# A change to a kernel

A Trainium2 kernel in raw Bass. Each change is traced through the code before it is run; then its result is given, and at the end why.

## The inputs

From the reference program:

~~~python
kernel_name = 'mk_adaln_d2_jaxref_r8_d7b011'
~~~

The reference program's inputs, by name, type and shape:

~~~text
L0_attn_x: float32 [4, 512, 256]
L0_attn_qkv_w: float32 [256, 6144]
L0_attn_qkv_b: float32 [6144]
L0_attn_out_w: float32 [2048, 256]
L0_attn_out_b: float32 [256]
L0_ffn_amp_w: float32 [256, 256]
L0_ffn_amp_b: float32 [256]
L0_ffn_ph_w: float32 [256, 256]
L0_ffn_ph_b: float32 [256]
L0_ffn_ent_w: float32 [2, 256, 1024]
L0_ffn_ent_b: float32 [2, 1024]
L0_ffn_ent_pw: float32 [2, 1024, 256]
L0_ffn_ent_pb: float32 [2, 256]
L0_ffn_path_w: float32 [2, 2, 256, 256]
L0_ffn_path_b: float32 [2, 2, 256]
L0_ffn_phase: float32 [2, 2, 256]
L0_ffn_ln3_g: float32 [2, 256]
L0_ffn_ln3_b: float32 [2, 256]
L0_ffn_ln4_g: float32 [2, 256]
L0_ffn_ln4_b: float32 [2, 256]
L0_c: float32 [4, 256]
L0_wmod: float32 [256, 1536]
L1_attn_w_qkv: float32 [768, 256]
L1_attn_b_qkv: float32 [768]
L1_attn_w_out: float32 [256, 256]
L1_attn_b_out: float32 [256]
L1_ffn_lut: float32 [16]
L1_ffn_gate_idx: int32 [688, 256]
L1_ffn_up_idx: int32 [688, 256]
L1_ffn_down_idx: int32 [256, 688]
L1_c: float32 [4, 256]
L1_wmod: float32 [256, 1536]
~~~

## The kernel

This version passes the check below. Parts that the changes do not touch are left out, as marked.

~~~python
import concourse.bass as bass
from concourse import mybir
F32 = mybir.dt.float32
F16 = mybir.dt.float16
I32 = mybir.dt.int32
ALU = mybir.AluOpType
ACT = mybir.ActivationFunctionType
AX = mybir.AxisListType
ds = bass.ds
P = 128
B, S, D = 4, 512, 256
KT = D // P
TB = S // P
NT = B * TB
H = 16
HD = 128
QKW, VW = 2 * H * HD, H * HD
LE, PWN, EW = 2, 2, 1024
EC = EW // P
# ... lines 20 to 25 left out
WS = 16.0
PS = 16.0
MASKED = 1e30
VALUE_UNITS = B * H
NSTEP = B * H
CHUNK = 1024
C_QKVB = 0
C_AMPB = C_QKVB + 3 * H
C_PHB = C_AMPB + KT
C_LN = C_PHB + KT
C_B1 = C_LN + 4 * LE * KT
C_ENTB = C_B1 + 3 * KT
NCOL = C_ENTB + LE * EC
R_OUTB, R_ENTPB, R_PATHB, R_PHASE, R_LN4G, R_LN4B, R_BOUT = 0, 1, 3, 7, 11, 12, 13
NROW = 14
QTILES = (3, 2, 0, 1)
# ... lines 42 to 48 stand in the diff
        self.n = 0
    def sem(self, name):
        self.n += 1
        return self.nc.alloc_semaphore(name)
    def sb(self, name, shape, dt):
        return self.nc.alloc_sbuf_tensor(name, shape, dt)
    def at(self, name, shape, dt, offset):
        return self.nc.alloc_sbuf_tensor_at(name, shape, dt, offset=offset)
def wait_apart(e, sem, value, passed):
    e.wait_ge(sem, value)
    if not isinstance(value, int):
        e.sem_inc(passed, 1)
def split3(pe, out, pairs, **kw):
    terms = []
    for (ah, al), (bh, bl) in pairs:
        terms += [(ah, bh), (ah, bl), (al, bh)]
    for i, (a, b) in enumerate(terms):
        ins = pe.matmul(out, a, b, start=(i == 0), stop=(i == len(terms) - 1), **kw)
    return ins
def build(nc, A, upto=9):
    k = Kit(nc)
    base = nc.sbuf_base + 31 & ~31
    slab = nc.alloc_sbuf_tensor("slab", [P, (nc.sbuf_usable_end - base) // 4 - 24], F32)
    base = base
    cur = [base]
    def place(name, shape, dt, at=None):
# ... lines 75 to 78 left out
        if at is None:
            at = cur[0]
            cur[0] = (at + n + 31) & ~31
        assert at + n <= nc.sbuf_usable_end, (name, at + n)
        t = k.at(name, shape, dt, at)
        return t, at, at + ((n + 31) & ~31)
    def new(name, shape, dt):
        return place(name, shape, dt)[0]
    def region(nbytes):
        at = cur[0]
        cur[0] = (at + nbytes + 31) & ~31
        return at
    x = new("x", [P, NT, D], F32)
    hT_hi = new("hT_hi", [P, KT, B * S], F16)
    hT_lo = new("hT_lo", [P, KT, B * S], F16)
    cols = new("cols", [P, NCOL], F32)
    modT = new("modT", [P, 2, 12, B], F32)
    ident = new("ident", [P, P], F32)
    zero16 = new("zero16", [P, S], F16)
    ones16 = new("ones16", [1, P], F16)
    mhalf = new("mhalf", [P, NT], F32)
    stats = new("stats", [P, NT, 6], F32)
    mean = new("mean", [P, NT], F32)
    half_var = new("half_var", [P, 4, NT], F32)
    vareps = new("vareps", [P, NT], F32)
# ... lines 104 to 110 stand in the diff
        p = [start]
        def f(name, shape, dt):
            t, _, p[0] = place(name, shape, dt, p[0])
            return t
        f.pos = p
        return f
    big0 = layout(BIG)
# ... lines 118 to 121 left out
    wo_hi = big0("wo_hi", [P, H, D], F16)
    wo_lo = big0("wo_lo", [P, H, D], F16)
# ... lines 124 to 130 left out
    stg = layout(STAGE)
    NSTAGE = 4
    stage = [stg(f"stage{i}", [P, KT * CHUNK], F32) for i in range(NSTAGE)]
    wk0 = layout(WORK)
    q_hi = wk0("q_hi", [P, S], F16)
# ... lines 136 to 152 stand in the diff
    wmod = wkm("wmod", [P, 2, KT, 6 * D], F32)
    cT = wkm("cT", [P, 2 * KT * B], F32)
    sil = wkm("sil", [P, 2 * KT * B], F32)
    sig = wkm("sig", [P, 2 * KT * B], F32)
    gcol = wkm("gcol", [P, 2 * 2 * B * KT], F32)
    gsgn = wkm("gsgn", [P, 2 * 2 * B * KT], F32)
    grow = wkm("grow", [2 * 2 * B * KT, P], F32)
    assert wkm.pos[0] <= end
    bank = [nc.alloc_psum_tensor(f"bank{i}", [P, 512], F32) for i in range(8)]
    gate_rows = nc.dram_tensor("gate_rows", [2 * 2 * B * KT, P], F32, kind="Internal").ap()
    SA, CA, GA, SB, CB, GB = (KT * i for i in range(6))
    s_passed = k.sem("waits_passed")
    def load_gate(sp, layer, which, sem):
        r0 = (layer * 2 + which) * B * KT
        src = gate_rows[r0:r0 + B * KT, :].rearrange("r d -> (r d)")
        return sp.dma_start(gate[:], bass.AP(tensor=src.tensor, offset=src.offset, ap=[[0, P], [1, B * D]])
# ... lines 169 to 180 left out
    def combine_stats(v, sem, b, done, eps):
# ... lines 182 to 185 left out
        v.tensor_tensor(dif, even_mean, odd_mean, ALU.subtract).then_inc(sem, 1)
        v.tensor_tensor(tot, even_mean, odd_mean, ALU.add).then_inc(sem, 1)
        v.scalar_tensor_tensor(m2, even_m2, D * eps, odd_m2, ALU.add, ALU.add).then_inc(sem, 1)
# ... lines 189 to 192 left out
        return v.scalar_tensor_tensor(vareps[:, tiles], m2, 1.0 / D, dd, ALU.mult, ALU.add)
    def ln_vector(v, s, xn, src, eps, tile_ready=None):
        with v.Fori(0, B) as b:
            for t in range(TB):
                if tile_ready is not None:
                    tile_ready(v, b, t)
                v.bn_stats(stats[:, b * TB + t, :], src(b, t)).then_inc(s.stats, 1)
            v.wait_ge(s.stats, b * TB + TB)
            combine_stats(v, s.aggr, b, 5 * b, eps).then_inc(s.vareps, 1)
        with v.Fori(0, B) as b:
            v.wait_ge(s.rstd, b + 1)
            for t in range(TB):
                v.tensor_scalar(xn[:, b * TB + t, :], src(b, t), mean[:, ds(b * TB + t, 1)],
                                rstd[:, ds(b * TB + t, 1)], ALU.subtract, ALU.mult).then_inc(s.xn, 1)
# ... lines 207 to 211 left out
    def ln_turn(pe, s, xn, step=0):
        for b in range(B):
            for c in range(KT):
                for t in range(TB):
                    if c == 0:
                        pe.wait_ge(s.xn, b * TB + t + 1)
                    ins = pe.transpose(bank[2 * b + c][:, t * P:(t + 1) * P],
                                       xn[:, b * TB + t, c * P:(c + 1) * P], ident[:, :])
                ins.then_inc(s.turned, 1)
    def ln_modulate(v, s, tmp, scale, bias):
        for b in range(B):
            for c in range(KT):
                v.wait_ge(s.turned, b * KT + c + 1)
                v.tensor_scalar(tmp[:, c, b * S:(b + 1) * S], bank[2 * b + c][:, :], scale(b, c), bias(b, c),
                                ALU.mult, ALU.add).then_inc(s.tmp, 1)
    def parts_hi(act, s, tmp):
        with act.Fori(0, B) as b:
            for c in range(KT):
                act.wait_ge(s.tmp, b * KT + c + 1)
                act.activation(hT_hi[:, c, ds(b * S, S)], tmp[:, c, ds(b * S, S)], ACT.Copy).then_inc(s.hi, 1)
    def parts_lo(g, s, tmp):
        with g.Fori(0, B) as b:
            for c in range(KT):
                g.wait_ge(s.hi, b * KT + c + 1)
                g.tensor_tensor(hT_lo[:, c, ds(b * S, S)], tmp[:, c, ds(b * S, S)],
                                hT_hi[:, c, ds(b * S, S)], ALU.subtract).then_inc(s.lo, 1)
    s_x, s_cols, s_c, s_wmod = (k.sem(n) for n in ("x_in", "cols_in", "c_in", "wmod_in"))
    s_slp = k.sem("slopes_in")
# ... lines 240 to 256 left out
    with nc.Block() as block:
        @block.sync
        def _(sp):
# ... lines 260 to 263 left out
            sp.dma_start(slopes[:], A["slopes"]).then_inc(s_slp, 16)
# ... lines 265 to 276 left out
        def _(g):
            g.memset(ident[:], 0.0).then_inc(s_const, 1)
# ... lines 279 to 287 left out
        def _(act):
            act.preload_act_table(ACT.Exp)
            act.wait_ge(s_c, 16)
            act.activation(sig[:], cT[:], ACT.Exp, scale=-1.0).then_inc(s_sig, 1)
            for i, (src, c, hi, lo, sign) in enumerate(chunks):
                act.wait_ge(s_stage[i % NSTAGE], 16 * (i // NSTAGE + 1))
                act.activation(chunk_view(hi, c), stage_view(i, hi), ACT.Copy, scale=sign * WS).then_inc(s_whi, 1)
# ... lines 295 to 298 left out
        def _(pe):
            pe.wait_ge(s_sil, 1)
            pe.wait_ge(s_wmod, 16)
            for layer in range(2):
                for j in range(12):
                    for c in range(KT):
                        ins = pe.matmul(bank[layer][:, j * B:(j + 1) * B],
# ... lines 306 to 308 left out
                ins.then_inc(s_modp, 1)
            pe.wait_ge(s_gcol, 1)
            pe.wait_ge(s_const, 5)
            pe.transpose(bank[2][0:32, 0:P], gcol[:, :], ident[:, :]).then_inc(s_gturn, 1)
# ... lines 313 to 316 left out
        def _(v):
            v.wait_ge(s_sig, 1)
            v.tensor_scalar(sig[:], sig[:], 1.0, None, ALU.add).then_inc(s_sig, 1)
            v.wait_ge(s_sig, 2)
            v.reciprocal(sig[:], sig[:]).then_inc(s_sig, 1)
# ... lines 322 to 328 left out
            for layer in range(2):
                for n, j in enumerate((GA, GB)):
# ... lines 331 to 333 left out
                for j in (CA, CB):
                    v.tensor_scalar(modT[:, layer, j:j + KT, :], modT[:, layer, j:j + KT, :], 1.0, None,
                                    ALU.add).then_inc(s_mod, 1)
# ... lines 337 to 339 left out
            v.scalar_tensor_tensor(gcol[:], gsgn[:], -1.0, gcol[:], ALU.add, ALU.mult).then_inc(s_mod, 1)
# ... lines 341 to 343 left out
            v.scalar_tensor_tensor(gcol[:], gsgn[:], -1.0, gcol[:], ALU.add, ALU.mult).then_inc(s_gcol, 1)
# ... lines 345 to 351 left out
            for i, (src, c, hi, lo, sign) in enumerate(chunks):
                v.wait_ge(s_whi, i + 1)
                v.scalar_tensor_tensor(chunk_view(lo, c), stage_view(i, hi), sign * WS, chunk_view(hi, c),
                                       ALU.mult, ALU.subtract).then_inc(s_wlo, 1)
    if upto == 0:
        s_dbg = k.sem("dbg")
        with nc.Block() as block:
            @block.sync
            def _(sp):
                sp.dma_start(A["dbg16"].rearrange("p (a n) -> p a n", a=4)[:, 0:2, :], hT_hi[:]).then_inc(s_dbg, 16)
                sp.dma_start(A["dbg16"].rearrange("p (a n) -> p a n", a=4)[:, 2:4, :], hT_lo[:]).then_inc(s_dbg, 16)
                sp.dma_start(A["out"], x[:]).then_inc(s_dbg, 16)
                sp.dma_start(A["dbg"], gate[:]).then_inc(s_dbg, 16)
# ... lines 365 to 370 stand in the diff
    gob = st1("gob", [P, B, D], F32)
    osum = st1("osum", [P, TB, D], F32)
    s_rows, s_bcol, s_dist, s_gob = (k.sem(n) for n in ("outb_in", "bias_cols", "dist", "gate_bias"))
    (s_vmm, s_vhi, s_vlo, s_qmm, s_qhi, s_qlo, s_kmm, s_khi, s_klo) = (
        k.sem(n) for n in ("v_mm", "v_hi_done", "v_lo_done", "q_mm", "q_hi_done", "q_lo_done", "k_mm",
                           "k_hi_done", "k_lo_done"))
    (s_alibi, s_scored, s_masked, s_exp, s_inv, s_norm, s_turned, s_pthi, s_ptlo) = (
# ... lines 378 to 381 left out
    def walk(step):
        def group(eng_n, b, g, r, kind):
            n = eng_n + r
            nxt_b, nxt_h = b, 4 * g + r + 1
            if r == 3 and kind in ("values", "last_loop"):
                nxt_b, nxt_h = (4 * b + g + 1) // 4, (4 * g + 4) % 16
            prev_h = 4 * g + r - 1
            values = None
            if kind == "values":
                values = (b + 1, g - 1)
            elif kind == "boundary":
                values = (b, 3)
                if r == 0:
                    prev_h = H - 1
            step(n, r % 2, nxt_b=nxt_b, nxt_h=nxt_h, prev_h=prev_h, values=values, tt=r,
                 boundary=(kind == "boundary" and r == 0), out_first=(kind == "boundary" and r == 1),
                 b=b, no_values=(kind == "last_loop"))
        return group
    def run_steps(e, step):
        group = walk(step)
        for r in range(4):
            if r == 0:
                step(0, 0, nxt_b=0, nxt_h=1, prev_h=None, values=(0, 3), tt=0, boundary=False,
                     out_first=False, b=0, no_values=False)
            else:
                step(r, r % 2, nxt_b=0, nxt_h=r + 1, prev_h=r - 1, values=(0, 3), tt=r, boundary=False,
                     out_first=(r == 1), b=0, no_values=False)
        with e.Fori(0, B - 1) as b:
            with e.Fori(1, 4) as g:
                for r in range(4):
                    group(16 * b + 4 * g, b, g, r, "values")
# ... lines 413 to 417 left out
        for r in range(4):
            n = NSTEP - 4 + r
            step(n, r % 2, nxt_b=(B - 1 if r < 3 else None), nxt_h=13 + r, prev_h=11 + r, values=None, tt=r,
                 boundary=False, out_first=False, b=B - 1, no_values=True)
        step(NSTEP, 0, nxt_b=None, nxt_h=None, prev_h=H - 1, values=None, tt=0, boundary=True,
             out_first=False, b=B, no_values=True, last=True)
    def gate_pair():
        return gate[:].rearrange("p (b d) -> p b d", b=B)
    with nc.Block() as block:
# ... lines 427 to 432 left out
        def _(g):
            g.iota(dist[:], pattern=[[-1, S]], base=S - P, channel_multiplier=1,
                   allow_small_or_imprecise_dtypes=True).then_inc(s_dist, 1)
            g.wait_ge(s_dist, 1)
            g.affine_select(out=dist[:], in_=dist[:], pattern=[[-1, S]], compare_op=ALU.is_ge, fill=MASKED,
# ... lines 438 to 461 stand in the diff
                        xt = x[:, TB * (b - 1) + t, :]
                        if t == 0:
                            g.wait_ge(s_gob, B)
                        g.tensor_tensor(xt, xt, gob[:, b - 1, :], ALU.add).then_inc(s_xadd, 1)
                    g.wait_ge(s_oread, 2 * b)
                    wait_apart(g, s_xadd, 5 * (b - 1) + TB, s_passed)
                    g.tensor_tensor(xb, xb, osum[:], ALU.add).then_inc(s_xadd, 1)
            run_steps(g, step)
        @block.scalar
        def _(act):
            act.preload_act_table(ACT.Exp)
            act.wait_ge(s_bcol, 3)
            def value_parts(tt, g, u):
                act.wait_ge(s_vmm, u + 1)
                return lambda bk: act.activation(v_hi[:, tt, ds(g * 512, 512)], bk[:, :], ACT.Copy
                                                 ).then_inc(s_vhi, 1)
            for tt in range(4):
                value_parts(tt, 0, tt)(pr[tt % 2])
# ... lines 480 to 513 stand in the diff
            v.tensor_scalar(bcol[:, 0:H], cols[:, C_QKVB:C_QKVB + H], -WS, None, ALU.mult).then_inc(s_bcol, 1)
            v.tensor_scalar(bcol[:, H:2 * H], cols[:, C_QKVB + H:C_QKVB + 2 * H], WS, None, ALU.mult
                            ).then_inc(s_bcol, 1)
            v.tensor_scalar(bcol[:, 2 * H:3 * H], cols[:, C_QKVB + 2 * H:C_QKVB + 3 * H], WS * PS, None,
                            ALU.mult).then_inc(s_bcol, 1)
            v.wait_ge(s_bcol, 3)
            def value_lo(tt, g, u, bk):
                v.wait_ge(s_vhi, u + 1)
                v.tensor_tensor(v_lo[:, tt, ds(g * 512, 512)], bk[:, :], v_hi[:, tt, ds(g * 512, 512)],
                                ALU.subtract).then_inc(s_vlo, 1)
            for tt in range(4):
                value_lo(tt, 0, tt, pr[tt % 2])
# ... lines 526 to 572 stand in the diff
                        v.wait_ge(s_xadd, 5 * b - 4)
                        v.scalar_tensor_tensor(osum[:, 2 * i:2 * i + 2, :],
                                               oa[i][:, :].rearrange("p (t d) -> p t d", t=2),
# ... lines 576 to 583 stand in the diff
            def project(out, hi, lo, col, b):
                return split3(pe, out, [((hi[:, c, ds(col, P)], lo[:, c, ds(col, P)]),
                                         (hT_hi[:, c, ds(b * S, S)], hT_lo[:, c, ds(b * S, S)]))
                                        for c in range(KT)])
            def values_of(b, tt, g, bk):
                tok = b * S + tt * P
                return split3(pe, bk[:, :], [((hT_hi[:, c, ds(tok, P)], hT_lo[:, c, ds(tok, P)]),
                                              (wv_hi[:, c, ds(g * 512, 512)], wv_lo[:, c, ds(g * 512, 512)]))
                                             for c in range(KT)]).then_inc(s_vmm, 1)
            for tt in range(4):
                if tt >= 2:
                    pe.wait_ge(s_vlo, tt - 1)
                values_of(0, tt, 0, pr[tt % 2])
            with pe.Fori(1, 3) as g:
                for tt in range(4):
                    pe.wait_ge(s_vlo, 4 * g + tt - 1)
                    values_of(0, tt, g, pr[tt % 2])
            pe.wait_ge(s_vlo, 12)
# ... lines 602 to 617 stand in the diff
                    pe.wait_ge(s_qlo, n + 1)
# ... lines 619 to 634 stand in the diff
                        o, w = JOFF[j], (TB - j) * P
# ... lines 636 to 652 stand in the diff
                    for t in range(TB):
                        for i, (ch, wh) in enumerate(((ctx_hi, wo_hi), (ctx_hi, wo_lo), (ctx_lo, wo_hi))):
                            ins = pe.matmul(oa[t // 2][:, (t % 2) * D:(t % 2 + 1) * D], ch[:, t * P:(t + 1) * P],
# ... lines 656 to 671 stand in the diff
        with nc.Block() as block:
            @block.sync
            def _(sp):
                sp.dma_start(A["out"], x[:]).then_inc(s_dbg, 16)
                sp.wait_ge(s_dbg, 16)
# ... lines 677 to 695 left out
    wk2 = layout(WORK)
# ... lines 697 to 701 left out
    assert b2.pos[0] <= WORK and wk2.pos[0] <= end, (b2.pos[0] - WORK, wk2.pos[0] - end)
# ... lines 703 to 712 left out
    with nc.Block() as block:
# ... lines 714 to 729 left out
        def _(act):
            act.preload_act_table(ACT.Sigmoid)
            act.wait_ge(s_amph, 16)
            act.activation(amph_hi[:], amph[:], ACT.Copy, scale=WS).then_inc(s_ahi, 1)
# ... lines 734 to 747 left out
            act.activation(turnm[:], turnm[:], ACT.Sin, scale=-TWO_PI).then_inc(s_ph, 1)
            for st in (1, 3, 0, 2):
                i = (1, 3, 0, 2).index(st)
                act.wait_ge(s_wp, i + 1)
                act.activation(wst_hi[:, st, :, :], wst[:], ACT.Copy, scale=WS).then_inc(s_whi2, 1)
        @block.tensor
        def _(pe):
# ... lines 755 to 769 left out
            for l in range(LE):
                for dt in range(KT):
                    for kc in range(EC):
                        ins = pe.matmul(bank[4 * l + dt][:, 0:D], entwT[:, l, kc, dt * P:(dt + 1) * P],
                                        entpw[:, l, kc, :], start=(kc == 0), stop=(kc == EC - 1))
                for kc in range(EC):
                    ins = pe.matmul(bank[4 * l + 2][0:1, 0:D], cols[:, C_ENTB + l * EC + kc:C_ENTB + l * EC + kc + 1],
                                    entpw[:, l, kc, :], start=(kc == 0), stop=(kc == EC - 1))
                ins.then_inc(s_wmm, 1)
        @block.vector
        def _(v):
            ln_vector(v, ln1, xn, lambda b, t: x[:, b * TB + t, :], EPS)
            v.wait_ge(s_ahi, 1)
            v.scalar_tensor_tensor(amph_lo[:].rearrange("p a k d -> p (a k d)"),
                                   amph[:].rearrange("p a k d -> p (a k d)"), WS,
                                   amph_hi[:].rearrange("p a k d -> p (a k d)"),
                                   ALU.mult, ALU.subtract).then_inc(s_alo, 1)
# ... lines 787 to 792 left out
            v.tensor_scalar(ph, ph, 1.0 / 6.283185307179586, 0.125, ALU.mult, ALU.add).then_inc(s_mod2, 1)
            v.wait_ge(s_mod2, 1)
            v.tensor_scalar(turnm[:], ph, ROUND, None, ALU.add).then_inc(s_ph, 1)
# ... lines 796 to 814 left out
            def finish(i, st):
# ... lines 816 to 820 left out
                v.tensor_scalar(brow_hi[:, st, :], wrow[:], WS, None, ALU.mult).then_inc(s_brow, 1)
# ... lines 822 to 830 left out
            for i, st in enumerate((1, 3, 0, 2)):
                l = st // 2
                if st % 2:
                    v.tensor_tensor(wst[:], path[:, l, 0, :, :], path[:, l, 1, :, :], ALU.add).then_inc(s_mod2, 1)
                    v.tensor_tensor(wrow[:], rows[0:1, R_PATHB + 2 * l, :], rows[0:1, R_PATHB + 2 * l + 1, :],
                                    ALU.add).then_inc(s_brow, 1)
# ... lines 837 to 858 left out
    with nc.Block() as block:
        @block.gpsimd
        def _(g):
# ... lines 862 to 868 left out
            def h_lo_part(cnt, b):
                for c in range(KT):
                    g.wait_ge(s_hhi, cnt + c + 1)
                    g.tensor_tensor(hT_lo[:, c, ds(b * S, S)], tmp[:, c, ds(b * S, S)],
                                    hT_hi[:, c, ds(b * S, S)], ALU.subtract).then_inc(s_hlo, 1)
            with g.Fori(0, B) as b:
                h_lo_part(KT * b, b)
            with g.Fori(0, B) as b:
                xb = x[:, ds(b * TB, TB), :]
                for t in range(TB):
                    xt = x[:, b * TB + t, :]
                    g.tensor_tensor(xt, xt, gate[:, ds(b * D, D)], ALU.add).then_inc(s_xb, 1)
# ... lines 881 to 908 left out
        def _(v):
# ... lines 910 to 921 left out
            for st in range(4):
                l = st // 2
                with v.Fori(0, B // 2) as b0:
                    for sl in range(2):
# ... lines 926 to 931 left out
                        combine_stats(v, s_ag, b, 5 * (B * st + b), EPS * WS * WS).then_inc(s_ve, 1)
                    for sl in range(2):
# ... lines 934 to 937 left out
                        for t in range(TB):
                            src = mmb[sl][t // 2][:, (t % 2) * D:(t % 2 + 1) * D]
# ... lines 940 to 943 left out
                            else:
                                v.scalar_tensor_tensor(xnq[sl][:, t, :], src, mu, gg[:, b, :],
                                                       ALU.subtract, ALU.mult).then_inc(s_xn, 1)
                    if st < 3:
                        for sl in range(2):
                            b = 2 * b0 + sl
                            for c in range(KT):
# ... lines 951 to 953 left out
                                v.tensor_scalar(tmp[:, c, ds(b * S, S)], trb[sl][c][:, :],
                                                cols[:, gcol_:gcol_ + 1], cols[:, bcol_:bcol_ + 1],
                                                ALU.mult, ALU.add).then_inc(s_h, 1)
                    else:
                        for sl in range(2):
                            b = 2 * b0 + sl
                            for t in range(TB):
# ... lines 961 to 963 left out
                                v.scalar_tensor_tensor(xt, xnq[sl][:, t, :], rstd[:, ds(b * TB + t, 1)], xt,
                                                       ALU.mult, ALU.add).then_inc(s_xb2, 1)
        @block.tensor
        def _(pe):
            pe.sem_inc(s_tn, 2 * KT)
            for st in range(4):
                with pe.Fori(0, B // 2) as b0:
                    for sl in range(2):
                        b = 2 * b0 + sl
                        pe.wait_ge(s_hlo, KT * (B * st + b) + KT)
                        for t in range(TB):
# ... lines 975 to 984 left out
                            for i, (a, w) in enumerate(terms):
                                ins = pe.matmul(out, a, w, start=(i == 0), stop=(i == len(terms) - 1))
                            ins.then_inc(s_mm, 1)
                    if st < 3:
                        for sl in range(2):
                            b = 2 * b0 + sl
                            pe.wait_ge(s_xn, 2 * TB + TB * (B * st + b) + TB)
                            for c in range(KT):
                                pe.wait_ge(s_h, KT * (B * (st + 1) + b - 2) + c + 1)
                                for t in range(TB):
                                    ins = pe.transpose(trb[sl][c][:, t * P:(t + 1) * P],
                                                       xnq[sl][:, t, c * P:(c + 1) * P], ident[:, :])
                                ins.then_inc(s_tn, 1)
# ... lines 998 to 1059 left out
    with nc.Block() as block:
# ... lines 1061 to 1076 left out
        def _(act):
            act.preload_act_table(ACT.Exp)
            act.wait_ge(s_wq1, 32)
            act.activation(wq1_hi[:, :, 0:D], wq1[:, :, 0:D], ACT.Copy, scale=-WS).then_inc(s_whi3, 1)
            act.activation(wq1_hi[:, :, D:3 * D], wq1[:, :, D:3 * D], ACT.Copy, scale=WS).then_inc(s_whi3, 1)
            act.activation(wo1_hi[:], wo1[:], ACT.Copy, scale=WS).then_inc(s_whi3, 1)
            parts_hi(act, lnc, tmp3)
            act.wait_ge(s_bc3, 3)
            with act.Fori(0, B) as b:
                for i in range(2 * KT):
                    act.wait_ge(s_pmm, 6 * b + i + 1)
                    act.activation(qk1_hi[:, i, ds(b * S, S)], bank[i][:, :], ACT.Identity,
                                   bias=bcol1[:, i:i + 1]).then_inc(s_phi, 1)
                for i in range(2):
                    act.wait_ge(s_pmm, 6 * b + 4 + i + 1)
                    act.activation(v1_hi[:, ds(b * TB + 2 * i, 2), :], bank[4 + i][:, :].rearrange(
                        "p (t d) -> p t d", t=2), ACT.Copy).then_inc(s_phi, 1)
        @block.vector
        def _(v):
            ln_vector(v, lnc, xn3, lambda b, t: x[:, b * TB + t, :], EPS)
            for i, (o, w, sg) in enumerate(((0, D, -WS), (D, 2 * D, WS))):
                v.wait_ge(s_whi3, i + 1)
                v.scalar_tensor_tensor(wq1_lo[:, :, o:o + w], wq1[:, :, o:o + w], sg, wq1_hi[:, :, o:o + w],
                                       ALU.mult, ALU.subtract).then_inc(s_wlo3, 1)
            v.wait_ge(s_whi3, 3)
            v.scalar_tensor_tensor(wo1_lo[:], wo1[:], WS, wo1_hi[:], ALU.mult, ALU.subtract).then_inc(s_wlo3, 1)
# ... lines 1103 to 1110 left out
            with v.Fori(0, B) as b:
                for i in range(2 * KT):
                    v.wait_ge(s_phi, 6 * b + i + 1)
                    v.scalar_tensor_tensor(qk1_lo[:, i, ds(b * S, S)], bank[i][:, :], bcol1[:, i:i + 1],
                                           qk1_hi[:, i, ds(b * S, S)], ALU.add, ALU.subtract).then_inc(s_plo, 1)
# ... lines 1116 to 1121 left out
        def _(pe):
            ln_turn(pe, lnc, xn3)
            pe.wait_ge(s_wlo3, 2)
            with pe.Fori(0, B) as b:
# ... lines 1126 to 1131 left out
                for i in range(2):
                    pe.wait_ge(s_plo, 6 * b + 4 + i + 1)
                    for t in (2 * i, 2 * i + 1):
                        tok = b * S + t * P
                        ins = split3(pe, bank[4 + i][:, (t % 2) * D:(t % 2 + 1) * D],
                                     [((hT_hi[:, c, ds(tok, P)], hT_lo[:, c, ds(tok, P)]),
                                       (wq1_hi[:, c, 2 * D:3 * D], wq1_lo[:, c, 2 * D:3 * D])) for c in range(KT)])
                    ins.then_inc(s_pmm, 1)
# ... lines 1140 to 1145 left out
    TRB = (4, 5, 0, 1)
# ... lines 1147 to 1151 left out
    with nc.Block() as block:
        @block.gpsimd
        def _(g):
# ... lines 1155 to 1157 left out
            def step(i, first, last):
                if not last:
                    wait_apart(g, s_iv1, i + 1, s_passed)
# ... lines 1161 to 1163 left out
                if not first:
                    for t in range(TB):
                        xt = x[:, TB * (i - 1) + t, :]
                        g.tensor_tensor(xt, xt, gbo[:, i - 1, :], ALU.add).then_inc(s_xa1, 1)
                    g.wait_ge(s_xa1, 5 * i - 1)
                    wait_apart(g, s_or1, 2 * i + 2, s_passed)
                    xb = x[:, ds(TB * (i - 1), TB), :]
                    g.tensor_tensor(xb, xb, osum1[:], ALU.add).then_inc(s_xa1, 1)
            run1(g, step)
        @block.scalar
        def _(act):
            act.preload_act_table(ACT.Exp)
            def step(i, first, last):
                if not last:
                    for t in range(TB):
                        act.wait_ge(s_mb1, TB * i + t + 1)
                        act.activation(prob1[:, t, :], bank[t][:, :], ACT.Exp, bias=sminb[:, t:t + 1],
                                       scale=-SCALE1, accum_out=ssum1[:, t:t + 1]).then_inc(s_ex1, 1)
                if not first:
                    for c in range(KT):
                        act.wait_ge(s_cm1, KT * (i - 1) + c + 1)
                        act.activation(ctx1_hi[:, c, :], bank[6 + c][:, :], ACT.Identity,
                                       bias=bcol1[:, 2 * KT + c:2 * KT + c + 1]).then_inc(s_ch1, 1)
                if not last:
                    for j in range(TB):
                        act.wait_ge(s_tn1, TB * i + j + 1)
                        act.activation(pt1_hi[:, j, :], bank[TRB[j]][:, :], ACT.Copy).then_inc(s_th1, 1)
            run1(act, step)
        @block.vector
        def _(v):
            v.sem_inc(s_or1, 2)
            v.wait_ge(s_lut, 16)
            v.tensor_scalar(lutb[:, 0, :], lutb[:, 0, :], WS, None, ALU.mult).then_inc(s_lut, 1)
# ... lines 1197 to 1244 left out
        def _(pe):
            def step(i, first, last):
# ... lines 1247 to 1256 left out
                if not first:
# ... lines 1258 to 1266 left out
                    for q in range(2):
                        for t in (2 * q, 2 * q + 1):
                            ins = split3(pe, bank[2 + q][:, (t % 2) * D:(t % 2 + 1) * D],
# ... lines 1270 to 1272 left out
                if not last:
                    pe.wait_ge(s_nm1, TB * i + TB)
                    for j in range(TB):
                        for t in range(TB):
                            ins = pe.transpose(bank[TRB[j]][:, t * P:(t + 1) * P],
# ... lines 1278 to 1303 left out
    with nc.Block() as block:
# ... lines 1305 to 1377 left out
        def _(pe):
# ... lines 1379 to 1389 left out
            def down(b):
                pe.wait_ge(s_mlo, 2 + IC * b + IC)
                for q in range(2):
                    pe.wait_ge(s_dread, 2 * b + q + 1)
                    for t in (2 * q, 2 * q + 1):
# ... lines 1395 to 1400 left out
                        ins = split3(pe, bank[4 + q][:, (t % 2) * D:(t % 2 + 1) * D], pairs)
# ... lines 1402 to 1407 left out
def host_layout(inputs):
# ... lines 1409 to 1428 left out
    a["slopes"] = np.tile(np.array([1.0 / 2.0 ** (i / 2.0) for i in range(H)], np.float32), (P, 1))
# ... lines 1430 to 1459 left out
~~~

## The check

Each version is built for the chip and then run in the instruction-level simulator with its race detector on. The run must end, and the outputs must be finite and agree with the reference within bounds. A version can fail by a data race, a semaphore race, a deadlock, NaN or inf, wrong values, a read of memory that it has not written, or a refusal by the build. The simulator fills memory that was never written with NaN and refuses most reads of bytes that still belong to an earlier tile.

## Change 1, to the kernel above

~~~diff
--- before.py
+++ after.py
@@ -42,7 +42,7 @@
 SOFF = {3: 0, 2: 512, 0: 896, 1: 1024}
 SW = 1280
 JOFF = {0: 0, 1: 512, 2: 896, 3: 1152}
-PT_UNITS = ((0,), (1,), (2, 3))
+PT_UNITS = ((1,), (2, 3), (0,))
 class Kit:
     def __init__(self, nc):
         self.nc = nc
@@ -104,7 +104,7 @@
     rstd = new("rstd", [P, NT], F32)
     gate = new("gate", [P, B * D], F32)
     BIG = region(130 * 1024)
-    WORK = region(31 * 1024)
+    WORK = region(26 * 1024)
     end = cur[0]
     assert end <= nc.sbuf_usable_end, end - nc.sbuf_usable_end
     def layout(start):
@@ -136,17 +136,17 @@
     q_lo = wk0("q_lo", [P, S], F16)
     k_hi = wk0("k_hi", [P, S], F16)
     k_lo = wk0("k_lo", [P, S], F16)
-    prob = [wk0(f"prob{i}", [P, SW], F32) for i in range(2)]
+    prob = wk0("prob", [P, SW], F32)
     pt_hi = wk0("pt_hi", [P, SW], F16)
     pt_lo = wk0("pt_lo", [P, SW], F16)
     ctx_hi = wk0("ctx_hi", [P, S], F16)
     ctx_lo = wk0("ctx_lo", [P, S], F16)
-    alibi = [wk0(f"alibi{i}", [P, S], F32) for i in range(2)]
+    alibi = wk0("alibi", [P, S], F32)
     dist = wk0("dist", [P, S], F32)
     slopes = wk0("slopes", [P, H], F32)
-    smin = wk0("smin", [P, 2, 4], F32)
-    ssum = wk0("ssum", [P, 2, 4], F32)
-    sinv = wk0("sinv", [P, 2, 4], F32)
+    smin = wk0("smin", [P, TB], F32)
+    ssum = wk0("ssum", [P, TB], F32)
+    sinv = wk0("sinv", [P, TB], F32)
     nbias = wk0("nbias", [P, 3 * H], F32)
     assert wk0.pos[0] <= end, wk0.pos[0] - end
     wkm = layout(WORK)
@@ -365,6 +365,8 @@
                 sp.wait_ge(s_dbg, 64)
         return
     pr, sc, tr, oa = bank[0:2], bank[2:4], bank[4:6], bank[6:8]
+    turned_bank = (tr[1], pr[1], tr[0])
+    score_out = {3: sc[0][:, 0:512], 2: sc[1][:, 0:384], 0: sc[1][:, 384:512], 1: tr[1][:, 0:256]}
     st1 = layout(STAGE)
     bcol = st1("bcol", [P, 3 * H], F32)
     outb = st1("outb", [P, D], F32)
@@ -438,24 +440,22 @@
                             base=S - P, channel_multiplier=1).then_inc(s_dist, 1)
             g.tensor_scalar(slopes[:], slopes[:], WS * WS, 1.0, ALU.mult, ALU.mult).then_inc(s_dist, 1)
             g.wait_ge(s_dist, 3)
-            def alibi_of(slot, head):
-                g.tensor_tensor(alibi[slot][:], dist[:], slopes[:, ds(head, 1)].broadcast_to([P, S]), ALU.mult
+            def alibi_of(head):
+                g.tensor_tensor(alibi[:], dist[:], slopes[:, ds(head, 1)].broadcast_to([P, S]), ALU.mult
                                 ).then_inc(s_alibi, 1)
-            alibi_of(0, 0)
+            alibi_of(0)
             g.wait_ge(s_rows, 16)
             for b in range(B):
                 g.tensor_tensor(gob[:, b, :], gate[:, b * D:(b + 1) * D], outb[:], ALU.mult).then_inc(s_gob, 1)
             def step(n, s, nxt_b, nxt_h, prev_h, boundary, b, last=False, **_):
-                if nxt_b is not None:
-                    if prev_h is not None:
-                        wait_apart(g, s_masked, 4 * n, s_passed)
-                    alibi_of(1 - s, nxt_h)
                 if not last:
                     wait_apart(g, s_inv, n + 1, s_passed)
                     for t in QTILES:
-                        part = prob[s][:, SOFF[t]:SOFF[t] + (t + 1) * P]
-                        g.tensor_scalar(part, part, sinv[:, s, t:t + 1], PS, ALU.mult, ALU.mult
+                        part = prob[:, SOFF[t]:SOFF[t] + (t + 1) * P]
+                        g.tensor_scalar(part, part, sinv[:, t:t + 1], PS, ALU.mult, ALU.mult
                                         ).then_inc(s_norm, 1)
+                if nxt_b is not None:
+                    alibi_of(nxt_h)
                 if boundary:
                     xb = x[:, ds(TB * (b - 1), TB), :]
                     for t in range(TB):
@@ -480,34 +480,38 @@
             with act.Fori(1, 3) as g:
                 for tt in range(4):
                     value_parts(tt, g, 4 * g + tt)(pr[tt % 2])
-            def q_k_hi(n1, head):
+            def q_part(n1, head):
                 act.wait_ge(s_qmm, n1 + 1)
                 act.activation(q_hi[:], pr[1][:, :], ACT.Identity, bias=bcol[:, ds(head, 1)]).then_inc(s_qhi, 1)
+            def k_part(n1, head):
                 act.wait_ge(s_kmm, n1 + 1)
                 act.activation(k_hi[:], pr[0][:, :], ACT.Identity, bias=bcol[:, ds(H + head, 1)]
                                ).then_inc(s_khi, 1)
-            q_k_hi(0, 0)
+            q_part(0, 0)
+            k_part(0, 0)
             def step(n, s, nxt_b, nxt_h, prev_h, values, tt, last=False, **_):
-                if prev_h is not None:
-                    for u, unit in enumerate(PT_UNITS):
-                        act.wait_ge(s_turned, 3 * n - 2 + u)
-                        w = sum((4 - j) * P for j in unit)
-                        act.activation(pt_hi[:, JOFF[unit[0]]:JOFF[unit[0]] + w], tr[u % 2][:, 0:w], ACT.Copy
-                                       ).then_inc(s_pthi, 1)
                 if not last:
                     for i, t in enumerate(QTILES):
                         act.wait_ge(s_masked, 4 * n + i + 1)
-                        part = prob[s][:, SOFF[t]:SOFF[t] + (t + 1) * P]
-                        act.activation(part, part, ACT.Exp, bias=smin[:, s, t:t + 1], scale=-1.0,
-                                       accum_out=ssum[:, s, t:t + 1]).then_inc(s_exp, 1)
+                        part = prob[:, SOFF[t]:SOFF[t] + (t + 1) * P]
+                        act.activation(part, part, ACT.Exp, bias=smin[:, t:t + 1], scale=-1.0,
+                                       accum_out=ssum[:, t:t + 1]).then_inc(s_exp, 1)
                 if prev_h is not None:
                     act.wait_ge(s_cmm, n)
                     act.activation(ctx_hi[:], pr[0][:, :], ACT.Identity, bias=bcol[:, ds(2 * H + prev_h, 1)]
                                    ).then_inc(s_chi, 1)
                 if nxt_b is not None:
-                    q_k_hi(n + 1, nxt_h)
+                    q_part(n + 1, nxt_h)
                 if values is not None:
-                    value_parts(tt, values[1], n + 12)(pr[1])
+                    value_parts(tt, values[1], n + 12)(tr[0])
+                if nxt_b is not None:
+                    k_part(n + 1, nxt_h)
+                if not last:
+                    for u, unit in enumerate(PT_UNITS):
+                        act.wait_ge(s_turned, 3 * n + u + 1)
+                        w = sum((4 - j) * P for j in unit)
+                        act.activation(pt_hi[:, JOFF[unit[0]]:JOFF[unit[0]] + w], turned_bank[u][:, 0:w], ACT.Copy
+                                       ).then_inc(s_pthi, 1)
             run_steps(act, step)
         @block.vector
         def _(v):
@@ -526,47 +530,44 @@
             with v.Fori(1, 3) as g:
                 for tt in range(4):
                     value_lo(tt, g, 4 * g + tt, pr[tt % 2])
-            def q_k_lo(n1, head):
+            def q_low(n1, head):
                 v.wait_ge(s_qhi, n1 + 1)
                 v.scalar_tensor_tensor(q_lo[:], pr[1][:, :], bcol[:, ds(head, 1)], q_hi[:], ALU.add,
                                        ALU.subtract).then_inc(s_qlo, 1)
+            def k_low(n1, head):
                 v.wait_ge(s_khi, n1 + 1)
                 v.scalar_tensor_tensor(k_lo[:], pr[0][:, :], bcol[:, ds(H + head, 1)], k_hi[:], ALU.add,
                                        ALU.subtract).then_inc(s_klo, 1)
-            q_k_lo(0, 0)
+            q_low(0, 0)
+            k_low(0, 0)
             def step(n, s, nxt_b, nxt_h, prev_h, values, tt, boundary, b, last=False, **_):
-                def turn_lo(u):
-                    v.wait_ge(s_pthi, 3 * n - 2 + u)
-                    unit = PT_UNITS[u]
-                    w = sum((4 - j) * P for j in unit)
-                    o = JOFF[unit[0]]
-                    v.tensor_tensor(pt_lo[:, o:o + w], tr[u % 2][:, 0:w], pt_hi[:, o:o + w], ALU.subtract
-                                    ).then_inc(s_ptlo, 1)
-                if prev_h is not None:
-                    turn_lo(0)
-                    turn_lo(1)
                 if not last:
                     v.wait_ge(s_alibi, n + 1)
                     for i, t in enumerate(QTILES):
-                        if i == 1 and prev_h is not None:
-                            turn_lo(2)
                         w = (t + 1) * P
-                        src = {3: sc[0][:, 0:512], 2: sc[1][:, 0:384], 0: sc[1][:, 384:512],
-                               1: sc[0][:, 0:256]}[t]
                         wait_apart(v, s_scored, 4 * n + (1, 3, 3, 4)[i], s_passed)
-                        v.tensor_tensor_reduce(prob[s][:, SOFF[t]:SOFF[t] + w], src,
-                                               alibi[s][:, S - w:S], 1.0 / (WS * WS), 3e38, ALU.add, ALU.min,
-                                               smin[:, s, t:t + 1]).then_inc(s_masked, 1)
+                        v.tensor_tensor_reduce(prob[:, SOFF[t]:SOFF[t] + w], score_out[t], alibi[:, S - w:S],
+                                               1.0 / (WS * WS), 3e38, ALU.add, ALU.min, smin[:, t:t + 1]
+                                               ).then_inc(s_masked, 1)
                     v.wait_ge(s_exp, 4 * n + 4)
-                    v.reciprocal(sinv[:, s, :], ssum[:, s, :]).then_inc(s_inv, 1)
-                elif prev_h is not None:
-                    turn_lo(2)
+                    v.reciprocal(sinv[:], ssum[:]).then_inc(s_inv, 1)
                 if prev_h is not None:
                     v.wait_ge(s_chi, n)
                     v.scalar_tensor_tensor(ctx_lo[:], pr[0][:, :], bcol[:, ds(2 * H + prev_h, 1)], ctx_hi[:],
                                            ALU.add, ALU.subtract).then_inc(s_clo, 1)
                 if nxt_b is not None:
-                    q_k_lo(n + 1, nxt_h)
+                    q_low(n + 1, nxt_h)
+                if values is not None:
+                    value_lo(tt, values[1], n + 12, tr[0])
+                if nxt_b is not None:
+                    k_low(n + 1, nxt_h)
+                if not last:
+                    for u, unit in enumerate(PT_UNITS):
+                        v.wait_ge(s_pthi, 3 * n + u + 1)
+                        w = sum((4 - j) * P for j in unit)
+                        o = JOFF[unit[0]]
+                        v.tensor_tensor(pt_lo[:, o:o + w], turned_bank[u][:, 0:w], pt_hi[:, o:o + w], ALU.subtract
+                                        ).then_inc(s_ptlo, 1)
                 if boundary:
                     v.wait_ge(s_omm, n)
                     for i in range(2):
@@ -576,8 +577,6 @@
                                                1.0 / (WS * PS * WS),
                                                gate[:, ds((b - 1) * D, D)].unsqueeze(1).broadcast_to([P, 2, D]),
                                                ALU.mult, ALU.mult).then_inc(s_oread, 1)
-                if values is not None:
-                    value_lo(tt, values[1], n + 12, pr[1])
             run_steps(v, step)
         @block.tensor
         def _(pe):
@@ -602,16 +601,16 @@
             project(pr[1][:, :], wqk_hi, wqk_lo, 0, 0).then_inc(s_qmm, 1)
             project(pr[0][:, :], wqk_hi, wqk_lo, H * HD, 0).then_inc(s_kmm, 1)
             def step(n, s, nxt_b, nxt_h, prev_h, values, tt, boundary, out_first, b, no_values, last=False):
-                def score(t, out, i):
+                def score(t):
                     w = (t + 1) * P
-                    split3(pe, out, [((q_hi[:, t * P:w], q_lo[:, t * P:w]), (k_hi[:, 0:w], k_lo[:, 0:w]))]
+                    split3(pe, score_out[t], [((q_hi[:, t * P:w], q_lo[:, t * P:w]), (k_hi[:, 0:w], k_lo[:, 0:w]))]
                            ).then_inc(s_scored, 1)
-                def turn(u, slot):
+                def turn(u):
                     o = 0
                     for j in PT_UNITS[u]:
                         for t in range(j, TB):
-                            ins = pe.transpose(tr[u % 2][:, o:o + P],
-                                               prob[slot][:, SOFF[t] + j * P:SOFF[t] + (j + 1) * P], ident[:, :])
+                            ins = pe.transpose(turned_bank[u][:, o:o + P],
+                                               prob[:, SOFF[t] + j * P:SOFF[t] + (j + 1) * P], ident[:, :])
                             o += P
                     ins.then_inc(s_turned, 1)
                 if not last:
@@ -619,16 +618,12 @@
                     pe.wait_ge(s_klo, n + 1)
                     if prev_h is not None:
                         pe.wait_ge(s_masked, 4 * n)
-                    score(3, sc[0][:, 0:512], 0)
-                    score(2, sc[1][:, 0:384], 1)
-                    score(0, sc[1][:, 384:512], 2)
+                    for t in QTILES:
+                        if t == 1 and prev_h is not None:
+                            pe.wait_ge(s_ptlo, 3 * n - 2)
+                        score(t)
                 if prev_h is not None:
-                    pe.wait_ge(s_ptlo, 3 * n - 2)
-                    turn(2, 1 - s)
-                if not last:
-                    pe.wait_ge(s_masked, 4 * n + 1)
-                    score(1, sc[0][:, 0:256], 3)
-                if prev_h is not None:
+                    pe.wait_ge(s_ptlo, 3 * n)
                     col = prev_h * HD
                     terms = []
                     for j in range(TB):
@@ -636,17 +631,25 @@
                         for vp, pp in ((v_hi, pt_hi), (v_hi, pt_lo), (v_lo, pt_hi)):
                             terms.append((j, vp[:, j, ds(col, HD)], pp[:, o:o + w]))
                     for i, (j, a, p_) in enumerate(terms):
-                        if i % 3 == 0 and 1 <= j <= 2:
-                            pe.wait_ge(s_ptlo, 3 * n - 2 + j)
                         ins = pe.matmul(pr[0][:, j * P:512], a, p_, start=(i == 0), stop=(i == len(terms) - 1))
                     ins.then_inc(s_cmm, 1)
                 if nxt_b is not None:
-                    pe.wait_ge(s_vlo, VALUE_UNITS if no_values else n + 12)
                     project(pr[1][:, :], wqk_hi, wqk_lo, nxt_h * HD, nxt_b).then_inc(s_qmm, 1)
+                if values is not None:
+                    values_of(values[0], tt, values[1], tr[0])
                 if prev_h is not None:
                     pe.wait_ge(s_clo, n)
                 if nxt_b is not None:
                     project(pr[0][:, :], wqk_hi, wqk_lo, (nxt_h + H) * HD, nxt_b).then_inc(s_kmm, 1)
+                if not last:
+                    pe.wait_ge(s_norm, 4 * n + 4)
+                    turn(0)
+                    if nxt_b is not None:
+                        pe.wait_ge(s_qlo, n + 2)
+                    turn(1)
+                    if values is not None:
+                        pe.wait_ge(s_vlo, n + 13)
+                    turn(2)
                 if prev_h is not None:
                     if out_first and not isinstance(n, int):
                         pe.wait_ge(s_oread, 2 * b)
@@ -656,16 +659,6 @@
                                             wh[:, prev_h, :], start=(out_first and t % 2 == 0 and i == 0),
                                             stop=False, skip_group_check=True)
                     ins.then_inc(s_omm, 1)
-                if values is not None:
-                    if nxt_b is not None:
-                        pe.wait_ge(s_qlo, n + 2)
-                    values_of(values[0], tt, values[1], pr[1])
-                if not last:
-                    pe.wait_ge(s_norm, 4 * n + 4)
-                    if prev_h is not None:
-                        pe.wait_ge(s_ptlo, 3 * n)
-                    turn(0, s)
-                    turn(1, s)
             run_steps(pe, step)
     def dump_x():
         s_dbg = k.sem("dbg")
~~~

### Trace

1. Hunks in order.
 - `PT_UNITS` becomes `((1,), (2, 3), (0,))`.
 - `WORK` shrinks from 31 to 26 KiB.
 - `prob` and `alibi` lose their second slot; `smin`, `ssum`, `sinv` become `[P, TB]`.
 - `turned_bank = (tr[1], pr[1], tr[0])` and `score_out` are new; score tile 1 moves to `tr[1]` (bank 5).
 - Gpsimd: `alibi_of` moves after the norm and its `s_masked` wait goes.
 - Scalar and vector: q and k parts are split, values use `tr[0]`, and the transposed parts move to the end of the same step.
 - Tensor: all scores, context, q, values, k, three turns, output projection; the `s_vlo` wait moves.

2. Does `WORK` still hold its layouts?
 - `wk0`: four q/k tiles 4096, `prob` 5120, `pt_hi` and `pt_lo` 5120, ctx 2048, `alibi` 2048, `dist` 2048, `slopes` 64, three padded statistics 96, `nbias` 192. The sum is 20832, below 26624.
 - `wkm`: `wmod` is 2*2*1536*4 = 24576, `cT`, `sil` and `sig` 192, `gcol` and `gsgn` 256, `grow` 512. The sum is 25536, which leaves 1088 bytes.
 - `wk2` is under `assert ... wk2.pos[0] <= end`, but its allocations (697 to 701) are left out. Its total cannot be formed. It stays an open build risk.

3. Are the new shapes legal?
 - Unit 0 has t=1..3, three blocks, 384 columns at `JOFF[1]`=512. Unit 1 has 256+128 = 384 columns at 896, and 896+256 = 1152 = `JOFF[3]`, so it is contiguous. Unit 2 has 512 columns at 0, exactly one bank.
 - `score_out[1]` is 128x256 in bank 5. The reduce has one PSUM input and one SBUF input, which the Trainium skill allows on VectorE. Gpsimd touches only SBUF.

4. Score counts: `for t in QTILES` issues 3, 2, 0, 1, giving `s_scored` 4n+1 to 4n+4. The vector waits `(1, 3, 3, 4)[i]`, so tile 2 is read only after tile 0, which shares `sc[1]`, has been written. Tile 0's start clears bits in a bank whose tile 2 group is already finished, and the data stays.

5. Bank 5 (`tr[1]`): can score 1 overwrite a turned unit still being read? Before it, `pe.wait_ge(s_ptlo, 3 * n - 2)`. At n=1 this is 1, unit 0 of step 0, whose subtract follows the scalar copy through `s_pthi`. In the other direction, `turn(0)` waits `s_norm` 4n+4. The chain is masked 4n+4, exp, reciprocal, `s_inv` n+1, norm, so score 1 was read first. At n=0 there is no earlier unit. Both directions are ordered.

6. Bank 1 (`pr[1]`): the q projection of step n overwrites unit 1 of step n-1. `pe.wait_ge(s_ptlo, 3 * n)` before the context matmuls covers this. `turn(1)` then waits `s_qlo` n+2; `q_low(n + 1)` raises it to exactly n+2. At n=63 no q is projected, and `s_qlo` 64 was met at the start of the step.

7. Bank 4 (`tr[0]`): `values_of` at n follows `s_ptlo` 3n, so unit 2 of n-1 has been read. `turn(2)` waits `s_vlo` n+13. Twelve units precede, and step n adds one: at n=0 the wait is 13, at n=51 it is 64. The sum 12+4+36+12 = 64 equals `VALUE_UNITS`. Steps 52 to 63 have no values, and 64 was already awaited.

8. Does dropping the old `s_vlo` wait expose `v_hi` and `v_lo`? Step n=4 has prev_h=3 and its values replace group 0 for batch 1. The context matmul of head 3 comes earlier on the tensor queue than `values_of`. The Trainium skill states that matmuls start and complete in program order, so `s_vmm` n+13 implies the old columns have been read. Group 3 of batch 0, units 12 to 15, is awaited in steps 0 to 3 and first read for head 12, at step 13.

9. Bank 0 (`pr[0]`): context follows `s_klo` n+1; the k projection follows `s_clo` n. The vector's `ctx_lo` follows `s_chi`. The final step has no new k and its old k was consumed in step 63.

10. Can step n+1 write the single `prob` while step n's turns read it? The vector's first write waits `s_scored` 4(n+1)+1, raised by a matmul queued after all three turns. With in-order completion the reads are over.
 - `smin` is rewritten after `s_exp` of the previous step was awaited.
 - `ssum` is rewritten after the reciprocal, through inv, norm, turn and `s_turned` to scalar.
 - `sinv` is rewritten after the norms, through `s_norm`, tensor and `s_scored`.

11. Can gpsimd overwrite `alibi` too early? `alibi_of(nxt_h)` comes after `wait_apart(g, s_inv, n + 1, s_passed)`. The reciprocal waited for `s_exp` 4n+4, and each exp waited for its mask, so the four reads of `alibi` are complete. The vector then waits `s_alibi` n+1: initial 1, then n+2 after step n; 64 in all by n=62. The removed wait was redundant.

12. `pt_hi`, `pt_lo` and `ctx_hi`: scalar writes `pt_hi` after `s_turned` 3n+1, and that turn is queued after the context matmuls that read the former contents. `pt_lo` follows `s_pthi`. `ctx_hi` follows `s_cmm` n, queued after the preceding output projection; `ctx_lo` follows `s_chi`. `q_hi` and `k_hi` follow projections queued after the scores that used them.

13. Do the reordered queues close a cycle? In a middle step n=20:
 - Tensor needs q, k lows 21 for the scores, `s_ptlo` 58 for score 1 and `s_ptlo` 60 for the context, all from step 19.
 - Vector masks, scalar exps, vector reciprocates, gpsimd norms.
 - Tensor's context needs nothing later; scalar gives ctx_hi, vector ctx_lo.
 - Then q, values, k match `q_part`, `value_parts`, `k_part` and `q_low`, `value_lo`, `k_low`. The k projection waits only for ctx_lo.
 - Turns wait for norm, `s_qlo` 22 and `s_vlo` 33, all earlier on the vector queue than pt_lo.
 No edge points backwards.

14. Boundary, n=16, b=1: the vector waits `s_omm` 16 after its last pt_lo. Tensor raises that after its turns, without needing the boundary result. Gpsimd writes the next alibi before it waits for `s_oread`. At n=17 tensor's `out_first` wait of `s_oread` 2b protects the output banks. At n=64 scores and turns are skipped, `s_ptlo` 192 is complete (64*3), and `s_omm` 64 ends the chain.

15. Semaphore races: each moved count still has its old incrementing engine, and step values stay consecutive (3 per step for turned, pthi, ptlo; 4 for scored, masked, norm). No wait can be met by another engine's increment in the changed lines.

16. Weighing: every shared bank and every newly single buffer has a closing wait. The riskiest new access is score 1 in `tr[1]` beside the turned unit, closed by `pe.wait_ge(s_ptlo, 3 * n - 2)` and by `s_norm` the other way. The only unseen item is the `wk2` total against 26 KiB. The forecast is that the version passes.

Verdict before the run: it passes the check (chance of passing: 85 in 100).

### Result

The version failed with a data race.

~~~text
RaceCondition: Single-core race (core 0)
WRITE(slopes_89) without proper synchronization with prior op WRITE(wmod_94) that updates wmod_in to 16, but this WRITE only waited on wmod_in >= 0. Both are SDMA packets (numbered per (queue, engine) ring, over the whole run, in the order their producers registered them): prior is packets on HWDGE queue of SP (qSPDynamicHW) engines 0,1,2,3,4,5,6,7,8,9,10,11,12,13,14,15 (#2 on engine 0); current is packets on HWDGE queue of SP (qSPDynamicHW) engines 0,1,2,3,4,5,6,7,8,9,10,11,12,13,14,15 (#4 on engine 0): same ring (engine 0), but no packet from #2 up to (not including) #4 carries DMB or WB, an [cut]
Prior Instruction I-106 :  SP DMACopy out=[dt.float32@wmod_94_set:[[6144, 128], [1, 6144]]] in=[dt.float32@in_wmod_set:[[6144, 128], [1, 6144]]] queue=qSPDynamicHW mode=Copy oob_is_err=True cce_op=AluOpType.bypass single_packet=False ant_dge_precooked=True  update:S[wmod_in]+=16
Current Instruction I-108 :  SP DMACopy out=[dt.float32@slopes_89_set:[[16, 128], [1, 16]]] in=[dt.float32@in_slopes_set:[[16, 128], [1, 16]]] queue=qSPDynamicHW mode=Copy oob_is_err=True cce_op=AluOpType.bypass single_packet=False ant_dge_precooked=True  update:S[slopes_in]+=16
~~~

## Trying a fix

The message, cut at its end, says that I-108's write of `slopes` did not wait for I-106's write of `wmod`: the later DMA waited only for wmod_in >= 0, while the earlier raises it to 16. Packets #2 and #4 share a ring, which does not order two writes. Both layouts start at WORK. In `wk0`, `slopes` formerly began at byte 27648, beyond wkm's 25536. With one `prob` (5120 less) and one `alibi` (2048 less) it begins at 20480, inside `wmod`'s 0 to 24576. Those two lines set it off. A wait for the load alone would still let slopes destroy weights the matmuls read. The repair must give `slopes` bytes outside both layouts; `new` takes 64 after `end`, within the 5120 saved. No other printed first-block transfer targets a `wk0` tile.

~~~diff
--- before.py
+++ after.py
@@ -144,5 +144,5 @@
     alibi = wk0("alibi", [P, S], F32)
     dist = wk0("dist", [P, S], F32)
-    slopes = wk0("slopes", [P, H], F32)
+    slopes = new("slopes", [P, H], F32)
     smin = wk0("smin", [P, TB], F32)
     ssum = wk0("ssum", [P, TB], F32)
~~~

`slopes` now lies past `end`, disjoint from `wmod`, so its early load needs no order against that load or its readers. Space is safe: 64 bytes against 5120 released, and `wk0` falls to 20768. The build reached simulation, so the `wk2` assertion held. The remaining risk is a second fault in the reordered attention steps or a left-out use of the bytes past `end`; the printed counts and waits there close, so a pass is likely. Chance of passing: 88 in 100.

The patched version passed the check.

The pass confirms that moving `slopes` past `end` cures the overlap, and that the new attention order holds in the simulator; the version was not run on a chip. No order is added. It gives up 64 of the 5120 released bytes and no part of the change. The phrase "Those two lines set it off" is too broad: single `prob` alone puts `slopes` at 22528, inside `wmod`, while single `alibi` alone leaves it at 25600, clear. The sentence "The repair must give `slopes` bytes outside both layouts" is too strict: bytes of `WORK` past `wkm`'s 25536, or a load ordered after the last read of `wmod`, would also do.

## Why change 1 failed

The rule comes from the code: `layout(WORK)` is called for both `wk0` and `wkm`, so a `wk0` tile written in the first block must lie clear of the `wkm` tiles or be written only after the writes and reads of those on its bytes. Before the change the second `prob` kept `slopes` clear; no wait did.

A chip could be harmed too. The Trainium skill's DMA page says two DMAs on the same engine are not ordered. If `wmod` lands last, the slopes are lost. If `slopes` lands last, it corrupts `wmod` unless the tensor engine, which in the printed lines waits for `s_wmod` 16 but not for `s_slp`, has already read it. Not run.

The trace in hindsight. Step 2 stopped short at "Does `WORK` still hold its layouts?" It added `wk0` to 20832 and `wkm` to 25536, both correct, but compared each only with 26624. It set no `wk0` offset beside `wkm`, though the printed `sp.dma_start(slopes[:], A["slopes"])` in the first block, beside `pe.wait_ge(s_wmod, 16)`, shows that tiles of both are live together.

Step 10 treated the shrunken buffers only as lost slots, never as a shift of everything placed after them. Step 16's "The only unseen item is the `wk2` total against 26 KiB" is therefore false, and so is its forecast; its claim about the shared banks and the newly single buffers holds, but `slopes` is neither. Step 13 is wrong to put the norm on the vector queue, since gpsimd does it after the reciprocal; its conclusion that no cycle closes stands. The `wk2` fear was not borne out: the build reached the simulator. The waits recounted in steps 5 to 7, 10 and 11 hold, and the patched version passed with them unchanged.

To carry over. When a change shrinks tiles in a layout overlaid on another, recompute the offset of every later tile, and compare each one written while tiles of the other layout are still live with those tiles: it needs separate bytes or an order after their last use. A fit within the region's end does not show this.
